# First full version of the ViT block kernel: patch embedding, focused linear attention with depthwise convolution, dense-expert FFN, on five hand-synchronised engines

A Trainium2 kernel in raw Bass, reviewed for correctness before it was run.

## The reference

~~~python
import numpy as np
import jax
import jax.numpy as jnp
def _softmax(x, axis=-1):
    return jax.nn.softmax(x, axis=axis)
def _gelu(x):
    return jax.nn.gelu(x, approximate=True)
def _silu(x):
    return jax.nn.silu(x)
def _sigmoid(x):
    return jax.nn.sigmoid(x)
def _layernorm(x, axis=-1, eps=1e-05):
    m = jnp.mean(x, axis=axis, keepdims=True)
    v = jnp.var(x, axis=axis, keepdims=True)
    return (x - m) / jnp.sqrt(v + eps)
def _scatter_add(tgt, idx, src, axis=0):
    return tgt.at[idx].add(src)
def _segment_sum(src, seg, n):
    return jax.ops.segment_sum(src, seg, n)
kernel_name = 'mk_vit_tower_cls_d1_tok_img1024_r4_96278c'
def setup_inputs(seed: int=0):
    np.random.seed(seed)
    _w = jnp.asarray
    def _rec_inputs():
        import jax
        import jax.numpy as jnp
        _rk = jax.random.key(seed)
        x = -0.00016672 + 0.999947 * jax.random.normal(jax.random.fold_in(_rk, 1), (64, 3, 96, 96), jnp.float32)
        cls_tok = 0.02 * jax.random.normal(jax.random.fold_in(_rk, 5), (1, 1, 256), jnp.float32)
        return (x, cls_tok)
    x, cls_tok = _rec_inputs()
    def _L0_tok_setup():
        import jax, jax.numpy as jnp
        import numpy as np
        B, C, H, W = (64, 3, 96, 96)
        P = 16
        HP, WP = (H // P, W // P)
        N = HP * WP
        F = C * P * P
        D = 256
        key = jax.random.key(seed)
        k1, k2, k3, k4, k5 = jax.random.split(key, 5)
        data = jax.random.normal(k1, (B, C, H, W), dtype=jnp.float32)
        lim = 1.0 / np.sqrt(F)
        W_lin = jax.random.uniform(k2, (D, F), minval=-lim, maxval=lim, dtype=jnp.float32)
        b_lin = jax.random.uniform(k3, (D,), minval=-lim, maxval=lim, dtype=jnp.float32)
        class_token = jax.random.normal(k4, (1, 1, D), dtype=jnp.float32)
        position_embeddings = jax.random.normal(k5, (1, N + 1, D), dtype=jnp.float32)
        return {'data': data, 'W_lin': W_lin, 'b_lin': b_lin, 'class_token': class_token, 'position_embeddings': position_embeddings}
    _L0_tok_all = _L0_tok_setup()
    _L0_tok_in = {k: v for k, v in _L0_tok_all.items() if k in ('W_lin', 'b_lin', 'class_token', 'position_embeddings')}
    del _L0_tok_all
    def _L0_attn_setup():
        import jax, jax.numpy as jnp
        import numpy as np
        FOCUS = 3
        EPS = 1e-06
        def _norm_last(t):
            return t / jnp.sum(t, axis=-1, keepdims=True)
        key = jax.random.key(seed)
        ks = jax.random.split(key, 6)
        B, N, C = (4, 1024, 256)
        s = 0.02
        return {'x': jax.random.normal(ks[0], (B, N, C), jnp.float32), 'w_qkv': jax.random.normal(ks[1], (3 * C, C), jnp.float32) * s, 'w_proj': jax.random.normal(ks[2], (C, C), jnp.float32) * s, 'b_proj': jax.random.normal(ks[3], (C,), jnp.float32) * s, 'w_dwc': jax.random.normal(ks[4], (C, 3), jnp.float32) * s, 'b_dwc': jax.random.normal(ks[5], (C,), jnp.float32) * s}
    _L0_attn_all = _L0_attn_setup()
    _L0_attn_in = {k: v for k, v in _L0_attn_all.items() if k in ('w_qkv', 'w_proj', 'b_proj', 'w_dwc', 'b_dwc')}
    del _L0_attn_all
    def _L0_ffn_setup():
        import jax, jax.numpy as jnp
        import numpy as np
        TEMPERATURE = 0.5
        CAPACITY_FACTOR = 1.25
        TOP_K = 1
        key = jax.random.key(seed)
        ks = jax.random.split(key, 5)
        B, S, D, H, E = (4, 512, 256, 512, 8)
        s = 0.02
        return {'x': jax.random.normal(ks[0], (B, S, D), jnp.float32), 'gate_w': jax.random.normal(ks[1], (E, D), jnp.float32) * s, 'gate_b': jnp.zeros((E,), jnp.float32), 'rms_w': jnp.ones((E,), jnp.float32), 'w1': jax.random.normal(ks[2], (E, D, H), jnp.float32) * s, 'b1': jnp.zeros((E, H), jnp.float32), 'w2': jax.random.normal(ks[3], (E, H, D), jnp.float32) * s, 'b2': jnp.zeros((E, D), jnp.float32)}
    _L0_ffn_all = _L0_ffn_setup()
    _L0_ffn_in = {k: v for k, v in _L0_ffn_all.items() if k in ('gate_w', 'gate_b', 'rms_w', 'w1', 'b1', 'w2', 'b2')}
    del _L0_ffn_all
    return {'x': x, 'cls_tok': cls_tok, 'L0_tok_W_lin': _L0_tok_in['W_lin'], 'L0_tok_b_lin': _L0_tok_in['b_lin'], 'L0_tok_class_token': _L0_tok_in['class_token'], 'L0_tok_position_embeddings': _L0_tok_in['position_embeddings'], 'L0_attn_w_qkv': _L0_attn_in['w_qkv'], 'L0_attn_w_proj': _L0_attn_in['w_proj'], 'L0_attn_b_proj': _L0_attn_in['b_proj'], 'L0_attn_w_dwc': _L0_attn_in['w_dwc'], 'L0_attn_b_dwc': _L0_attn_in['b_dwc'], 'L0_ffn_gate_w': _L0_ffn_in['gate_w'], 'L0_ffn_gate_b': _L0_ffn_in['gate_b'], 'L0_ffn_rms_w': _L0_ffn_in['rms_w'], 'L0_ffn_w1': _L0_ffn_in['w1'], 'L0_ffn_b1': _L0_ffn_in['b1'], 'L0_ffn_w2': _L0_ffn_in['w2'], 'L0_ffn_b2': _L0_ffn_in['b2']}
def reference(x, cls_tok, L0_tok_W_lin, L0_tok_b_lin, L0_tok_class_token, L0_tok_position_embeddings, L0_attn_w_qkv, L0_attn_w_proj, L0_attn_b_proj, L0_attn_w_dwc, L0_attn_b_dwc, L0_ffn_gate_w, L0_ffn_gate_b, L0_ffn_rms_w, L0_ffn_w1, L0_ffn_b1, L0_ffn_w2, L0_ffn_b2):
    import jax
    import jax.numpy as jnp
    def _L0_tok_ref(data, W_lin, b_lin, class_token, position_embeddings):
        import jax, jax.numpy as jnp
        import numpy as np
        B, C, H, W = (64, 3, 96, 96)
        P = 16
        HP, WP = (H // P, W // P)
        N = HP * WP
        F = C * P * P
        D = 256
        b = data.shape[0]
        x = data.reshape(b, C, HP, P, WP, P)
        x = x.transpose(0, 2, 4, 1, 3, 5).reshape(b, N, F)
        x = jnp.einsum('bnf,df->bnd', x, W_lin) + b_lin
        cls = jnp.broadcast_to(class_token, (b, 1, D))
        out = jnp.concatenate([cls, x], axis=1) + position_embeddings
        return out
    def _L0_attn_ref(x, w_qkv, w_proj, b_proj, w_dwc, b_dwc):
        import jax, jax.numpy as jnp
        import numpy as np
        FOCUS = 3
        EPS = 1e-06
        def _norm_last(t):
            return t / jnp.sum(t, axis=-1, keepdims=True)
        B, N, C = x.shape
        H = 16
        d = C // H
        qkv = jnp.einsum('bnc,oc->bno', x, w_qkv).reshape(B, N, 3, H, d)
        qkv = jnp.transpose(qkv, (2, 0, 3, 1, 4))
        q, k, v = (qkv[0], qkv[1], qkv[2])
        q = _norm_last(jax.nn.relu(q) + EPS)
        k = _norm_last(jax.nn.relu(k) + EPS)
        q = _norm_last(q ** FOCUS)
        k = _norm_last(k ** FOCUS)
        kv = jnp.einsum('bhnd,bhne->bhde', k, v)
        z = 1.0 / (jnp.einsum('bhnd,bhd->bhn', q, k.sum(axis=2)) + EPS)
        out = jnp.einsum('bhnd,bhde,bhn->bhne', q, kv, z)
        out = jnp.transpose(out, (0, 2, 1, 3)).reshape(B, N, C)
        xp = jnp.pad(out, ((0, 0), (1, 1), (0, 0)))
        conv = xp[:, 0:N, :] * w_dwc[:, 0] + xp[:, 1:N + 1, :] * w_dwc[:, 1] + xp[:, 2:N + 2, :] * w_dwc[:, 2] + b_dwc
        out = out + conv
        return jnp.einsum('bnc,oc->bno', out, w_proj) + b_proj
    def _L0_ffn_ref(x, gate_w, gate_b, rms_w, w1, b1, w2, b2):
        import jax, jax.numpy as jnp
        import numpy as np
        TEMPERATURE = 0.5
        CAPACITY_FACTOR = 1.25
        TOP_K = 1
        B, S, D = x.shape
        E = gate_w.shape[0]
        xf = x.reshape(-1, D)
        N = xf.shape[0]
        logits = xf @ gate_w.T + gate_b
        eps = jnp.finfo(logits.dtype).eps
        ms = jnp.mean(logits * logits, axis=-1, keepdims=True)
        logits = logits * jax.lax.rsqrt(ms + eps) * rms_w
        gates = jax.nn.softmax(logits / TEMPERATURE, axis=-1)
        g, idx = jax.lax.top_k(gates, TOP_K)
        g, idx = (g[:, 0], idx[:, 0])
        capacity = min(int(np.ceil(N * TOP_K / E * CAPACITY_FACTOR)), N)
        counts = jnp.zeros((E,), jnp.int32).at[idx].add(1)
        active = (counts > 0) & (capacity >= 1)
        mask = active[idx].astype(gates.dtype)
        masked = g * mask
        norm_g = masked / (masked + 1e-06)
        h = jax.nn.gelu(jnp.einsum('nd,edh->neh', xf, w1) + b1, approximate=False)
        y = jnp.einsum('neh,ehd->ned', h, w2) + b2
        out = (y * norm_g[:, None, None]).sum(axis=1)
        return out.reshape(B, S, D)
    h = _L0_tok_ref(x, L0_tok_W_lin, L0_tok_b_lin, L0_tok_class_token, L0_tok_position_embeddings)
    h = jnp.concatenate([jnp.broadcast_to(cls_tok, (h.shape[0], 1, h.shape[2])), h], axis=1)
    h = h + _L0_attn_ref(_layernorm(h, axis=-1), L0_attn_w_qkv, L0_attn_w_proj, L0_attn_b_proj, L0_attn_w_dwc, L0_attn_b_dwc)
    h = h + _L0_ffn_ref(_layernorm(h, axis=-1), L0_ffn_gate_w, L0_ffn_gate_b, L0_ffn_rms_w, L0_ffn_w1, L0_ffn_b1, L0_ffn_w2, L0_ffn_b2)
    return h
_drawn_inputs = setup_inputs
def setup_inputs(seed=0):
    import zlib
    import numpy as np
    out = dict(_drawn_inputs(seed))
    spreads = {'L0_ffn_gate_b': (0.0, 2.0),
     'L0_ffn_rms_w': (1.0, 0.6),
     'L0_ffn_b1': (0.0, 0.1),
     'L0_ffn_b2': (0.0, 0.1)}
    factors = {'L0_tok_b_lin': 3.157,
     'L0_attn_b_proj': 2.768,
     'L0_attn_w_dwc': 57.012,
     'L0_attn_b_dwc': 6.87,
     'L0_ffn_gate_w': 64.0,
     'cls_tok': 3.844}
    for name, (base, spread) in spreads.items():
        noise = np.random.default_rng([zlib.crc32(name.encode()), seed]).standard_normal(out[name].shape)
        drawn = base * np.exp(spread * noise) if base else spread * noise
        out[name] = jnp.asarray(drawn.astype(out[name].dtype))
    for name, factor in factors.items():
        out[name] = (out[name] * factor).astype(out[name].dtype)
    return out
~~~

## The kernel

A first version; none has passed the check yet.

The kernel computes the whole block for 64 images in eight chunks of eight, with every weight resident in SBUF. While the FFN of chunk c runs as 32 hidden steps, the attention of chunk c+1 is threaded through the same steps, and the patch embedding of chunk c+2 follows them. FFN operands are split into float32r high and low parts and multiplied in three passes. Attention drops both of the reference's normalisations of q, by folding the epsilon into an extra denominator column, and handles three images per 114-token tile through zero-spread queries and image-masked values.

~~~python
from contextlib import ExitStack
import concourse.bass as bass
from concourse import mybir
F32 = mybir.dt.float32
F32R = mybir.dt.float32r
ALU = mybir.AluOpType
ACT = mybir.ActivationFunctionType
AX = mybir.AxisListType.X
IMAGES, CHAN, SIDE, PATCH = 64, 3, 96, 16
GRID = SIDE // PATCH
PATCHES = GRID * GRID
SEQ = PATCHES + 2
D = 256
KT = D // 128
PIX = CHAN * PATCH * PATCH
PKT = PIX // 128
HEADS, HD = 16, 16
EXPERTS, HID = 8, 512
MT = EXPERTS * HID // 128
CHUNKS = 8
IMG = IMAGES // CHUNKS
TOK = IMG * SEQ
PTOK = IMG * PATCHES
TI = 3
TT = TI * SEQ
TILE0 = [0, 3, 5]
NT = len(TILE0)
HPK = 128 // HD
KVW = TI * 128 + TI
KVE = 2 * NT * KT
NUMW = 128 + HPK
ATT_EPS = 1e-6
LN_EPS = 1e-5
RMS_EPS = 1.1920928955078125e-07
GATE_SCALE = 2.0
NORM_EPS = 1e-6
GBUF = 2
SBUF_G = 3
LAG = 2
STAGES = 4
def kv_bank(j):
    return j if j < 4 else j - 2
def spread(q, t):
    ap = q[:, :, t, :]
    (pitch, parts), (k_step, k_n), _ = ap.ap
    return bass.AP(ap.tensor, ap.offset, [[pitch, parts], [k_step, k_n], [TT + SEQ, TI], [1, SEQ]])
def vit_block(nc, x_p, w_lin, w_qkv, w_proj, gate_w, w_ffn, vecs, b1, rows, consts, out):
    with ExitStack() as ctx:
        def sb(name, shape, dt=F32):
            return ctx.enter_context(nc.sbuf_tensor(name, shape, dt))
        def sem(name):
            return ctx.enter_context(nc.semaphore(name))
        ffn_hi = sb("ffn_hi", [128, MT, 512], F32R)
        ffn_lo = sb("ffn_lo", [128, MT, 512], F32R)
        lin_sb = sb("lin_sb", [128, PKT, D])
        qkv_sb = sb("qkv_sb", [128, KT, 3 * D])
        proj_sb = sb("proj_sb", [128, KT, D])
        gate_sb = sb("gate_sb", [128, KT, 128])
        NV = SEQ - 1 + 1 + 1 + 1 + 3 + 1 + EXPERTS
        vec_sb = sb("vec_sb", [128, KT, NV])
        b1_sb = sb("b1_sb", [128, MT])
        row_sb = sb("row_sb", [TT, D + 2 * EXPERTS])
        con_sb = sb("con_sb", [128, 128 + 128 + HPK + TI])
        ident = con_sb[:, 0:128]
        block_mask = con_sb[:, 128:256]
        head_mask = con_sb[:, 256:256 + HPK]
        img_mask = con_sb[0:TT, 256 + HPK:256 + HPK + TI]
        pos_raw = vec_sb[:, :, 0:SEQ - 1]
        o = SEQ - 1
        class_raw = vec_sb[:, :, o:o + 1]
        cls_raw = vec_sb[:, :, o + 1:o + 2]
        blin_raw = vec_sb[:, :, o + 2:o + 3]
        dwc = vec_sb[:, :, o + 3:o + 6]
        b_dwc = vec_sb[:, :, o + 6:o + 7]
        b2_raw = vec_sb[:, :, o + 7:o + 7 + EXPERTS]
        b_proj = row_sb[:, 0:D]
        gate_b = row_sb[:, D:D + EXPERTS]
        rms_w = row_sb[:, D + EXPERTS:D + 2 * EXPERTS]
        pos_sb = sb("pos_sb", [128, KT, PATCHES])
        w_mid = sb("w_mid", [128, KT])
        b2_sum = sb("b2_sum", [128, KT])
        neg_half = sb("neg_half", [TT, NT])
        feat_h = sb("feat_h", [128, KT, IMG, SEQ])
        tok_hb = sb("tok_hb", [TT, NT, D])
        tok_a = sb("tok_a", [TT, NT, D])
        tok_b = sb("tok_b", [TT, NT, D])
        feat_1 = sb("feat_1", [128, KT, TOK])
        feat_2 = sb("feat_2", [128, KT, TOK])
        feat_3 = sb("feat_3", [128, KT, TOK])
        x2_hi = sb("x2_hi", [128, KT, TOK], F32R)
        x2_lo = sb("x2_lo", [128, KT, TOK], F32R)
        g_hi = sb("g_hi", [128, SBUF_G, TOK], F32R)
        g_lo = sb("g_lo", [128, SBUF_G, TOK], F32R)
        q_spread = sb("q_spread", [128, KT, NT, TI * TT])
        v_masked = sb("v_masked", [TT, 2, KT, KVW])
        kvx = sb("kvx", [128, PKT * PTOK])
        kv_sb = kvx[:, 0:2 * KT * TI * NUMW].rearrange("p (b k i n) -> p b k i n", b=2, k=KT, i=TI)
        x_sb = kvx[:, :].rearrange("p (k n) -> p k n", k=PKT)
        wide = sb("wide", [128, 2 * NT * D + GBUF * TOK])
        tok_h2c = wide[0:TT, 0:NT * D].rearrange("p (t d) -> p t d", t=NT)
        tok_h2n = wide[0:TT, NT * D:2 * NT * D].rearrange("p (t d) -> p t d", t=NT)
        gel = wide[:, 2 * NT * D:].rearrange("p (b n) -> p b n", b=GBUF)
        stage = wide[:, 0:STAGES * 512].rearrange("p (s n) -> p s n", s=STAGES)
        stats = sb("stats", [TT, NT, 6])
        mean = sb("mean", [TT, NT])
        ls = sb("ls", [TT, 5, NT])
        var_e = sb("var_e", [TT, NT])
        rstd = sb("rstd", [TT, NT])
        k_sum = sb("k_sum", [TT, NT * HEADS])
        k_inv = sb("k_inv", [TT, NT * HEADS])
        z_inv = sb("z_inv", [TT, NT * HEADS])
        lg = sb("lg", [TT, 5, NT, EXPERTS])
        gs = sb("gs", [TT, 8, NT])
        gate_n = sb("gate_n", [TT, NT])
        gate_c = sb("gate_c", [TT, NT])
        ps_a = ctx.enter_context(nc.psum_tensor("ps_a", [128, 4, 512], F32))
        ps_h = ctx.enter_context(nc.psum_tensor("ps_h", [128, 2, 512], F32))
        ps_y = ctx.enter_context(nc.psum_tensor("ps_y", [128, KT, 512], F32))
        ps_tok01 = ps_a[0:TT, 0:2, :].rearrange("p b n -> p (b n)")[:, 0:NT * D].rearrange("p (t d) -> p t d", t=NT)
        ps_tok23 = ps_a[0:TT, 2:4, :].rearrange("p b n -> p (b n)")[:, 0:NT * D].rearrange("p (t d) -> p t d", t=NT)
        ps_feat01 = ps_a[:, 0:2, 0:TOK]
        ps_feat23 = ps_a[:, 2:4, 0:TOK]
        ld_small = sem("ld_small")
        ld_lin = sem("ld_lin")
        ld_x = sem("ld_x")
        ld_att = sem("ld_att")
        ld_stage = [sem(f"ld_stage{s}") for s in range(STAGES)]
        w_hi_done = sem("w_hi_done")
        w_lo_done = sem("w_lo_done")
        table = sem("table")
        zeroed_p = sem("zeroed_p")
        zeroed = sem("zeroed")
        patch_ps = sem("patch_ps")
        h_feat = sem("h_feat")
        h_tok = sem("h_tok")
        stat1 = sem("stat1")
        rstd1 = sem("rstd1")
        hb_ready = sem("hb_ready")
        xn1 = sem("xn1")
        x1_ps = sem("x1_ps")
        x1_sb = sem("x1_sb")
        q_ps = sem("q_ps")
        q_relu = sem("q_relu")
        q_sq = sem("q_sq")
        q_cube = sem("q_cube")
        kv_ps = sem("kv_ps")
        k_relu = sem("k_relu")
        k_sq = sem("k_sq")
        k_cube = sem("k_cube")
        k_total = sem("k_total")
        k_recip = sem("k_recip")
        k_norm = sem("k_norm")
        v_ready = sem("v_ready")
        kvp_ps = sem("kvp_ps")
        kvp_sb = sem("kvp_sb")
        num_ps = sem("num_ps")
        z_ready = sem("z_ready")
        o_tok = sem("o_tok")
        o_ps = sem("o_ps")
        c_mid = sem("c_mid")
        c_add = sem("c_add")
        proj_ps = sem("proj_ps")
        h2_ready = sem("h2_ready")
        stat2 = sem("stat2")
        rstd2 = sem("rstd2")
        xn2 = sem("xn2")
        x2_ps = sem("x2_ps")
        x2_f = sem("x2_f")
        logit_ps = sem("logit_ps")
        gate_v = sem("gate_v")
        gate_rms = sem("gate_rms")
        gate_t = sem("gate_t")
        x2_hi_ok = sem("x2_hi_ok")
        x2_lo_ok = sem("x2_lo_ok")
        h2_moved = sem("h2_moved")
        hid_ps = sem("hid_ps")
        gelu_ok = sem("gelu_ok")
        g_hi_ok = sem("g_hi_ok")
        g_lo_ok = sem("g_lo_ok")
        y_part = sem("y_part")
        y_feat = sem("y_feat")
        y_tok = sem("y_tok")
        out_sb = sem("out_sb")
        stored = sem("stored")
        GSTEPS = 15
        LSTEPS = NT + 7
        TABLES = KT + KT + 4 + 2 * KT
        SPLIT = 2
        feat_toks = [slice(SEQ * i, SEQ * i + TT) for i in TILE0]
        block = ctx.enter_context(nc.Block())
        @block.sync
        def _(sp):
            sp.dma_start(x_sb, x_p[0]).then_inc(ld_x, 16)
            sp.dma_start(lin_sb[:, :, :], w_lin).then_inc(ld_lin, 16)
            sp.dma_start(vec_sb[:, :, :], vecs).then_inc(ld_small, 16)
            sp.dma_start(con_sb[:, :], consts).then_inc(ld_small, 16)
            sp.dma_start(row_sb[:, :], rows).then_inc(ld_small, 16)
            sp.dma_start(b1_sb[:, :], b1).then_inc(ld_small, 16)
            sp.dma_start(qkv_sb[:, :, :], w_qkv).then_inc(ld_att, 16)
            sp.dma_start(proj_sb[:, :, :], w_proj).then_inc(ld_att, 16)
            sp.dma_start(gate_sb[:, :, :], gate_w).then_inc(ld_att, 16)
            for m in range(MT):
                if m >= STAGES:
                    sp.wait_ge(w_lo_done, m - STAGES + 1)
                sp.dma_start(stage[:, m % STAGES, :], w_ffn[m]).then_inc(ld_stage[m % STAGES], 16)
            sp.wait_ge(num_ps, NT)
            sp.dma_start(x_sb, x_p[1]).then_inc(ld_x, 16)
            def load_next(c):
                sp.wait_ge(num_ps, (c + 1) * NT + NT)
                sp.dma_start(x_sb, x_p[c + 2]).then_inc(ld_x, 16)
            def store(c):
                sp.wait_ge(out_sb, c * NT + NT)
                sp.dma_start(out[c, 0:2 * TT, :].rearrange("(t p) d -> p t d", t=2),
                             tok_b[:, 0:2, :]).then_inc(stored, 16)
                sp.dma_start(out[c, 2 * TT:TOK, :], tok_b[3 * TT - TOK:TT, 2, :]).then_inc(stored, 16)
            with sp.Fori(0, CHUNKS - 2) as c:
                load_next(c)
                store(c)
            store(CHUNKS - 2)
            store(CHUNKS - 1)
            sp.wait_ge(stored, 32 * CHUNKS)
        @block.tensor
        def _(pe):
            def patch(p, mt):
                if mt == 0:
                    pe.wait_ge(ld_x, 16 * p + 16)
                for k in range(PKT):
                    mm = pe.matmul(ps_a[:, mt, 0:PTOK], lin_sb[:, k, mt * 128:mt * 128 + 128],
                                   x_sb[:, k, :], start=(k == 0), stop=(k == PKT - 1))
                mm.then_inc(patch_ps, 1)
            def to_tok(dst, src, done):
                for t in range(NT):
                    for k in range(KT):
                        mm = pe.transpose(dst[:, t, k * 128:k * 128 + 128], src[:, k, feat_toks[t]], ident)
                mm.then_inc(done, 1)
            def to_feat(dst, src, done):
                for t in range(NT):
                    for k in range(KT):
                        mm = pe.transpose(dst[:, k, feat_toks[t]], src[:, t, k * 128:k * 128 + 128],
                                          ident[0:TT, 0:TT])
                mm.then_inc(done, 1)
            def kv_tiles(tiles):
                for t in tiles:
                    for k in range(KT):
                        mm = pe.matmul(ps_a[0:TT, 1 + t, :], feat_1[:, k, feat_toks[t]],
                                       qkv_sb[:, k, D:3 * D], start=(k == 0), stop=(k == KT - 1))
                    mm.then_inc(kv_ps, 1)
            def kv_product(a, j):
                t, k = j // KT, j % KT
                if k == 0 or j == 3:
                    pe.wait_ge(v_ready, a * NT + (NT if j >= 3 else t + 1))
                if j >= 4:
                    pe.wait_ge(kvp_sb, a * KVE + 2 * (j - 2) + 2)
                pe.matmul(ps_a[:, kv_bank(j), 0:KVW], tok_a[:, t, k * 128:k * 128 + 128],
                          v_masked[:, t % 2, k, :], start=True, stop=True).then_inc(kvp_ps, 1)
            def attend(a, s):
                if s == 0:
                    pe.wait_ge(h_feat, a * KT + KT)
                    to_tok(ps_tok01, feat_h[:, :, :, :].rearrange("p k i s -> p k (i s)"), h_tok)
                if s == 3:
                    pe.wait_ge(xn1, a * NT + NT)
                    to_feat(ps_feat23, tok_a, x1_ps)
                if s == 5:
                    pe.wait_ge(x1_sb, a + 1)
                    pe.wait_ge(hb_ready, a + 1)
                    for mt in range(KT):
                        for k in range(KT):
                            mm = pe.matmul(ps_a[:, mt, 0:TOK], qkv_sb[:, k, mt * 128:mt * 128 + 128],
                                           feat_1[:, k, :], start=(k == 0), stop=(k == KT - 1))
                    mm.then_inc(q_ps, 1)
                if s == 7:
                    pe.wait_ge(q_relu, a + 1)
                    kv_tiles([0, 1])
                if s == 8:
                    kv_tiles([2])
                if s == 12:
                    pe.wait_ge(k_norm, a + 1)
                    kv_product(a, 0)
                    kv_product(a, 1)
                    kv_product(a, 2)
                if s == 14:
                    kv_product(a, 3)
                if s == 15:
                    kv_product(a, 4)
                if s == 16:
                    kv_product(a, 5)
                if s in (16, 17, 18):
                    t = s - 16
                    pe.wait_ge(q_cube, a * NT + t + 1)
                    pe.wait_ge(kvp_sb, a * KVE + 2 * KT * (t + 1))
                    for k in range(KT):
                        for i in range(TI):
                            mm = pe.matmul(ps_a[0:TT, t, k * 256:k * 256 + NUMW],
                                           q_spread[:, k, t, i * TT:i * TT + TT],
                                           kv_sb[:, t % 2, k, i, :], start=(i == 0), stop=(i == TI - 1))
                    mm.then_inc(num_ps, 1)
                if s == 20:
                    pe.wait_ge(o_tok, a + 1)
                    to_feat(ps_feat23, tok_a, o_ps)
                if s == 23:
                    pe.wait_ge(c_add, a * 2 * KT + 2 * KT)
                    for t in range(NT):
                        for k in range(KT):
                            mm = pe.matmul(ps_tok01[:, t, :], feat_1[:, k, feat_toks[t]], proj_sb[:, k, :],
                                           start=(k == 0), stop=(k == KT - 1))
                    mm.then_inc(proj_ps, 1)
                if s == 26:
                    pe.wait_ge(xn2, a * NT + NT)
                    to_feat(ps_feat23, tok_a, x2_ps)
                if s == 28:
                    pe.wait_ge(x2_f, a + 1)
                    for t in range(NT):
                        for k in range(KT):
                            mm = pe.matmul(ps_a[0:TT, 0, t * 128:t * 128 + 128], feat_2[:, k, feat_toks[t]],
                                           gate_sb[:, k, :], start=(k == 0), stop=(k == KT - 1))
                    mm.then_inc(logit_ps, 1)
            def three_passes(dst, w_cols, m, hi, lo, first, last):
                for n, (w, x) in enumerate(((ffn_hi, hi), (ffn_lo, hi), (ffn_hi, lo))):
                    mm = pe.matmul(dst, w[:, m, w_cols], x, start=(first and n == 0), stop=(last and n == 2))
                return mm
            def hidden(c, m):
                if m == 0:
                    pe.wait_ge(x2_lo_ok, c + 1)
                if m >= 2:
                    pe.wait_ge(gelu_ok, c * MT + m - 1)
                for k in range(KT):
                    mm = three_passes(ps_h[:, m % 2, 0:TOK], slice(k * 128, k * 128 + 128), m,
                                      x2_hi[:, k, :], x2_lo[:, k, :], k == 0, k == KT - 1)
                mm.then_inc(hid_ps, 1)
            def back(c, m):
                pe.wait_ge(g_lo_ok, c * MT + m + 1)
                if m == 0:
                    pe.wait_ge(y_feat, c * KT)
                for k in range(KT):
                    mm = three_passes(ps_y[:, k, 0:TOK], slice(256 + k * 128, 256 + k * 128 + 128), m,
                                      g_hi[:, m % SBUF_G, :], g_lo[:, m % SBUF_G, :], m == 0, m == MT - 1)
                mm.then_inc(y_part, 1)
            def body(c, with_attend, with_patch):
                for m in range(MT):
                    hidden(c, m)
                    if with_attend:
                        attend(c + 1, m)
                    if m >= LAG:
                        back(c, m - LAG)
                if with_patch:
                    pe.wait_ge(gate_v, (c + 1) * GSTEPS + 1)
                    patch(c + 2, 0)
                for m in range(MT - LAG, MT):
                    back(c, m)
                if with_patch:
                    patch(c + 2, 1)
                pe.wait_ge(y_feat, c * KT + KT)
                to_tok(ps_tok23, feat_1, y_tok)
            pe.wait_ge(ld_lin, 16)
            for mt in range(KT):
                patch(0, mt)
            pe.wait_ge(ld_att, 48)
            pe.wait_ge(table, TABLES)
            pe.wait_ge(zeroed, 1)
            pe.wait_ge(ld_small, 64)
            for s in range(MT):
                attend(0, s)
            pe.wait_ge(gate_v, 1)
            for mt in range(KT):
                patch(1, mt)
            pe.wait_ge(w_lo_done, MT)
            with pe.Fori(0, CHUNKS - 2) as c:
                body(c, True, True)
            body(CHUNKS - 2, True, False)
            body(CHUNKS - 1, False, False)
        @block.scalar
        def _(act):
            def attend(a, s, c=None):
                if s == 4:
                    act.wait_ge(x1_ps, a + 1)
                    act.activation(feat_1[:, :, :], ps_feat23, ACT.Copy).then_inc(x1_sb, 1)
                if s == 6:
                    act.wait_ge(q_relu, a + 1)
                    act.activation(feat_3[:, :, :], feat_2[:, :, :], ACT.Square).then_inc(q_sq, 1)
                if s in (9, 10, 13):
                    t = {9: 0, 10: 1, 13: 2}[s]
                    if t == 0:
                        act.wait_ge(k_relu, a + 1)
                        if c is not None:
                            act.wait_ge(stored, 32 * c)
                        act.activation(tok_b[:, :, :], tok_a[:, :, :], ACT.Square).then_inc(k_sq, 1)
                    if t == 2:
                        act.wait_ge(kvp_ps, a * NT * KT + KT)
                    for i in range(TI):
                        v = act.activation(v_masked[:, t % 2, :, i * 128:i * 128 + 128],
                                           ps_a[0:TT, 1 + t, D:2 * D].rearrange("p (k e) -> p k e", k=KT),
                                           ACT.Copy, scale=img_mask[:, i:i + 1])
                    v.then_inc(v_ready, 1)
                if s == 21:
                    act.wait_ge(o_ps, a + 1)
                    for k in range(KT):
                        act.activation(feat_1[:, k, :], ps_a[:, 2 + k, 0:TOK], ACT.Identity,
                                       bias=b_dwc[:, k, :], scale=w_mid[:, k:k + 1]).then_inc(c_mid, 1)
                if s == 27:
                    act.wait_ge(x2_ps, a + 1)
                    act.activation(feat_2[:, :, :], ps_feat23, ACT.Copy).then_inc(x2_f, 1)
                if s == 31:
                    act.wait_ge(gate_v, a * GSTEPS + 8)
                    act.activation(lg[:, 2, :, :], lg[:, 1, :, :], ACT.Tanh, scale=GATE_SCALE / 2).then_inc(gate_t, 1)
            def take_over(a):
                act.wait_ge(h2_ready, a + 1)
                act.activation(tok_h2c, tok_h2n, ACT.Copy).then_inc(h2_moved, 1)
                act.wait_ge(gate_v, a * GSTEPS + GSTEPS)
                act.activation(gate_c[:, :], gate_n[:, :], ACT.Copy).then_inc(h2_moved, 1)
            def body(c, with_attend):
                for m in range(MT):
                    act.wait_ge(hid_ps, c * MT + m + 1)
                    if m >= GBUF:
                        act.wait_ge(g_lo_ok, c * MT + m - GBUF + 1)
                    act.activation(gel[:, m % GBUF, :], ps_h[:, m % 2, 0:TOK], ACT.Gelu,
                                   bias=b1_sb[:, m:m + 1]).then_inc(gelu_ok, 1)
                    if with_attend:
                        attend(c + 1, m, c)
                act.wait_ge(y_part, c * MT + MT)
                for k in range(KT):
                    act.activation(feat_1[:, k, :], ps_y[:, k, 0:TOK], ACT.Identity,
                                   bias=b2_sum[:, k:k + 1]).then_inc(y_feat, 1)
                if with_attend:
                    act.wait_ge(out_sb, c * NT + NT)
                    take_over(c + 1)
            act.wait_ge(ld_small, 64)
            act.wait_ge(table, TABLES)
            for s in range(MT):
                for m in range(SPLIT * s, min(SPLIT * s + SPLIT, MT)):
                    act.wait_ge(ld_stage[m % STAGES], 16 * (m // STAGES) + 16)
                    act.activation(ffn_hi[:, m, :], stage[:, m % STAGES, :], ACT.Copy).then_inc(w_hi_done, 1)
                attend(0, s)
            take_over(0)
            with act.Fori(0, CHUNKS - 2) as c:
                body(c, True)
            body(CHUNKS - 2, True)
            body(CHUNKS - 1, False)
        @block.vector
        def _(dve):
            def f32(ap):
                return ap.bitcast(F32)
            def layer_stats(a, src, stat):
                base = a * LSTEPS
                for t in range(NT):
                    dve.bn_stats(stats[:, t, :], src[:, t, :]).then_inc(stat, 1)
                dve.wait_ge(stat, base + NT)
                dve.tensor_tensor(ls[:, 0, :], stats[:, :, 1], stats[:, :, 4], ALU.add).then_inc(stat, 1)
                dve.tensor_tensor(ls[:, 1, :], stats[:, :, 1], stats[:, :, 4], ALU.subtract).then_inc(stat, 1)
                dve.tensor_tensor(ls[:, 2, :], stats[:, :, 2], stats[:, :, 5], ALU.add).then_inc(stat, 1)
                dve.wait_ge(stat, base + NT + 3)
                dve.tensor_tensor(ls[:, 3, :], ls[:, 1, :], ls[:, 1, :], ALU.mult).then_inc(stat, 1)
                dve.tensor_scalar(ls[:, 4, :], ls[:, 2, :], 1.0 / D, LN_EPS, ALU.mult, ALU.add).then_inc(stat, 1)
                dve.tensor_scalar(mean[:, :], ls[:, 0, :], 0.5, None, ALU.mult).then_inc(stat, 1)
                dve.wait_ge(stat, base + NT + 6)
                dve.scalar_tensor_tensor(out=var_e[:, :], in0=ls[:, 3, :], scalar=0.25, in1=ls[:, 4, :],
                                         op0=ALU.mult, op1=ALU.add).then_inc(stat, 1)
            def normalise(a, src, done):
                for t in range(NT):
                    dve.tensor_scalar(tok_a[:, t, :], src[:, t, :], mean[:, t:t + 1], rstd[:, t:t + 1],
                                      ALU.subtract, ALU.mult).then_inc(done, 1)
            def kv_evacuate(a, j):
                t, k = j // KT, j % KT
                dve.wait_ge(kvp_ps, a * NT * KT + j + 1)
                if j == 2 * KT:
                    dve.wait_ge(num_ps, a * NT + 1)
                ps = ps_a[:, kv_bank(j), 0:KVW]
                dve.tensor_tensor(kv_sb[:, t % 2, k, :, 0:128],
                                  ps[:, 0:TI * 128].rearrange("p (i e) -> p i e", i=TI),
                                  block_mask.unsqueeze(1).to_broadcast([128, TI, 128]), ALU.mult).then_inc(kvp_sb, 1)
                dve.scalar_tensor_tensor(out=kv_sb[:, t % 2, k, :, 128:NUMW],
                                         in0=ps[:, TI * 128:TI * 128 + TI].unsqueeze(2).to_broadcast([128, TI, HPK]),
                                         scalar=ATT_EPS,
                                         in1=head_mask.unsqueeze(1).to_broadcast([128, TI, HPK]),
                                         op0=ALU.add, op1=ALU.mult).then_inc(kvp_sb, 1)
            def attend(a, s):
                heads = lambda ap: ap.rearrange("p t (h e) -> p (t h) e", e=HD)
                if s == 1:
                    dve.wait_ge(h_tok, a + 1)
                    layer_stats(a, ps_tok01, stat1)
                    dve.tensor_tensor(tok_hb[:, :, :], ps_tok01,
                                      b_proj.unsqueeze(1).to_broadcast([TT, NT, D]), ALU.add).then_inc(hb_ready, 1)
                if s == 2:
                    dve.wait_ge(rstd1, a + 1)
                    normalise(a, ps_tok01, xn1)
                if s == 6:
                    dve.wait_ge(q_ps, a + 1)
                    dve.tensor_scalar(feat_2[:, :, :], ps_feat01, 0.0, ATT_EPS, ALU.max, ALU.add).then_inc(q_relu, 1)
                if s == 7:
                    dve.wait_ge(q_sq, a + 1)
                    for t in range(NT):
                        dve.tensor_tensor(spread(q_spread, t),
                                          feat_3[:, :, feat_toks[t]].rearrange("p k (i s) -> p k i s", i=TI),
                                          feat_2[:, :, feat_toks[t]].rearrange("p k (i s) -> p k i s", i=TI),
                                          ALU.mult).then_inc(q_cube, 1)
                if s == 9:
                    dve.wait_ge(kv_ps, a * NT + NT)
                    dve.tensor_scalar(tok_a[:, :, :], ps_a[0:TT, 1:4, 0:D], 0.0, ATT_EPS,
                                      ALU.max, ALU.add).then_inc(k_relu, 1)
                if s == 10:
                    dve.wait_ge(k_sq, a + 1)
                    dve.tensor_tensor(tok_b[:, :, :], tok_b[:, :, :], tok_a[:, :, :], ALU.mult).then_inc(k_cube, 1)
                    dve.wait_ge(k_cube, a + 1)
                    dve.tensor_reduce(k_sum[:, :], heads(tok_b[:, :, :]), AX, ALU.add).then_inc(k_total, 1)
                if s == 11:
                    dve.wait_ge(k_total, a + 1)
                    dve.reciprocal(k_inv[:, :], k_sum[:, :]).then_inc(k_recip, 1)
                    dve.wait_ge(k_recip, a + 1)
                    dve.tensor_tensor(heads(tok_a[:, :, :]), heads(tok_b[:, :, :]),
                                      k_inv[:, :].unsqueeze(2).to_broadcast([TT, NT * HEADS, HD]),
                                      ALU.mult).then_inc(k_norm, 1)
                if s == 13:
                    for j in (0, 1, 2):
                        kv_evacuate(a, j)
                if s == 15:
                    kv_evacuate(a, 3)
                if s == 17:
                    for j in (4, 5):
                        kv_evacuate(a, j)
                if s == 19:
                    dve.wait_ge(num_ps, a * NT + NT)
                    halves = ps_a[0:TT, 0:NT, :].rearrange("p t (k n) -> p (t k) n", k=KT)
                    z = z_inv[:, :].rearrange("p (g h) -> p g h", h=HPK)
                    dve.reciprocal(z, halves[:, :, 128:NUMW]).then_inc(z_ready, 1)
                    dve.wait_ge(z_ready, a + 1)
                    dve.tensor_tensor(tok_a[:, :, :].rearrange("p t (k h e) -> p (t k) h e", k=KT, e=HD),
                                      halves[:, :, 0:128].rearrange("p g (h e) -> p g h e", e=HD),
                                      z.unsqueeze(3).to_broadcast([TT, NT * KT, HPK, HD]), ALU.mult).then_inc(o_tok, 1)
                if s == 21:
                    o_img = ps_feat23.rearrange("p k (i s) -> p k i s", s=SEQ)
                    c_img = feat_1[:, :, :].rearrange("p k (i s) -> p k i s", s=SEQ)
                    for side in range(2):
                        for k in range(KT):
                            dst = c_img[:, k, :, 1:SEQ] if side == 0 else c_img[:, k, :, 0:SEQ - 1]
                            src = o_img[:, k, :, 0:SEQ - 1] if side == 0 else o_img[:, k, :, 1:SEQ]
                            if side == 0:
                                dve.wait_ge(c_mid, a * KT + k + 1)
                            else:
                                dve.wait_ge(c_add, a * 2 * KT + k + 1)
                            dve.scalar_tensor_tensor(out=dst, in0=src, scalar=dwc[:, k, 2 * side:2 * side + 1],
                                                     in1=dst, op0=ALU.mult, op1=ALU.add).then_inc(c_add, 1)
                if s == 24:
                    dve.wait_ge(proj_ps, a + 1)
                    dve.wait_ge(h2_moved, 2 * a)
                    dve.wait_ge(hb_ready, a + 1)
                    dve.tensor_tensor(tok_h2n, ps_tok01, tok_hb[:, :, :], ALU.add).then_inc(h2_ready, 1)
                    dve.wait_ge(h2_ready, a + 1)
                    layer_stats(a, tok_h2n, stat2)
                if s == 25:
                    dve.wait_ge(rstd2, a + 1)
                    normalise(a, tok_h2n, xn2)
                if s == 29:
                    dve.wait_ge(logit_ps, a + 1)
                    logits = ps_a[0:TT, 0, 0:NT * 128].rearrange("p (t n) -> p t n", t=NT)[:, :, 0:EXPERTS]
                    dve.tensor_tensor(lg[:, 0, :, :], logits,
                                      gate_b.unsqueeze(1).to_broadcast([TT, NT, EXPERTS]), ALU.add).then_inc(gate_v, 1)
                    dve.wait_ge(gate_v, a * GSTEPS + 1)
                    dve.tensor_tensor(lg[:, 1, :, :], lg[:, 0, :, :], lg[:, 0, :, :], ALU.mult).then_inc(gate_v, 1)
                    dve.wait_ge(gate_v, a * GSTEPS + 2)
                    dve.tensor_reduce(gs[:, 0, :], lg[:, 1, :, :], AX, ALU.add).then_inc(gate_v, 1)
                    dve.wait_ge(gate_v, a * GSTEPS + 3)
                    dve.tensor_scalar(gs[:, 1, :], gs[:, 0, :], 1.0 / EXPERTS, RMS_EPS,
                                      ALU.mult, ALU.add).then_inc(gate_v, 1)
                if s == 30:
                    dve.wait_ge(gate_rms, a + 1)
                    dve.tensor_tensor(lg[:, 3, :, :], lg[:, 0, :, :],
                                      gs[:, 2, :].unsqueeze(2).to_broadcast([TT, NT, EXPERTS]),
                                      ALU.mult).then_inc(gate_v, 1)
                    dve.wait_ge(gate_v, a * GSTEPS + 5)
                    dve.tensor_tensor(lg[:, 4, :, :], lg[:, 3, :, :],
                                      rms_w.unsqueeze(1).to_broadcast([TT, NT, EXPERTS]), ALU.mult).then_inc(gate_v, 1)
                    dve.wait_ge(gate_v, a * GSTEPS + 6)
                    dve.tensor_reduce(gs[:, 3, :], lg[:, 4, :, :], AX, ALU.max).then_inc(gate_v, 1)
                    dve.wait_ge(gate_v, a * GSTEPS + 7)
                    dve.tensor_tensor(lg[:, 1, :, :], lg[:, 4, :, :],
                                      gs[:, 3, :].unsqueeze(2).to_broadcast([TT, NT, EXPERTS]),
                                      ALU.subtract).then_inc(gate_v, 1)
            def gate_end(a):
                dve.wait_ge(gate_t, a + 1)
                dve.tensor_scalar(lg[:, 0, :, :], lg[:, 2, :, :], 1.0, None, ALU.add).then_inc(gate_v, 1)
                dve.tensor_scalar(lg[:, 3, :, :], lg[:, 2, :, :], -1.0, 1.0, ALU.mult, ALU.add).then_inc(gate_v, 1)
                dve.wait_ge(gate_v, a * GSTEPS + 10)
                dve.reciprocal(lg[:, 4, :, :], lg[:, 3, :, :]).then_inc(gate_v, 1)
                dve.wait_ge(gate_v, a * GSTEPS + 11)
                dve.tensor_tensor(lg[:, 1, :, :], lg[:, 0, :, :], lg[:, 4, :, :], ALU.mult).then_inc(gate_v, 1)
                dve.wait_ge(gate_v, a * GSTEPS + 12)
                dve.tensor_reduce(gs[:, 4, :], lg[:, 1, :, :], AX, ALU.add).then_inc(gate_v, 1)
                dve.wait_ge(gate_v, a * GSTEPS + 13)
                dve.tensor_scalar(gs[:, 5, :], gs[:, 4, :], NORM_EPS, 1.0, ALU.mult, ALU.add).then_inc(gate_v, 1)
                dve.wait_ge(gate_v, a * GSTEPS + 14)
                dve.reciprocal(gate_n[:, :], gs[:, 5, :]).then_inc(gate_v, 1)
            def split_input(a, running):
                dve.wait_ge(x2_f, a + 1)
                if running:
                    dve.wait_ge(hid_ps, a * MT)
                dve.tensor_copy(x2_hi[:, :, :], feat_2[:, :, :]).then_inc(x2_hi_ok, 1)
                dve.wait_ge(x2_hi_ok, a + 1)
                dve.tensor_tensor(x2_lo[:, :, :], feat_2[:, :, :], f32(x2_hi[:, :, :]),
                                  ALU.subtract).then_inc(x2_lo_ok, 1)
            def add_position(p):
                for k in range(KT):
                    dve.wait_ge(patch_ps, p * KT + k + 1)
                    dve.tensor_tensor(feat_h[:, k, :, 2:SEQ],
                                      ps_a[:, k, 0:PTOK].rearrange("p (i s) -> p i s", i=IMG),
                                      pos_sb[:, k, :].unsqueeze(1).to_broadcast([128, IMG, PATCHES]),
                                      ALU.add).then_inc(h_feat, 1)
            def body(c, with_attend, with_patch):
                for m in range(MT):
                    dve.wait_ge(gelu_ok, c * MT + m + 1)
                    if m >= SBUF_G:
                        dve.wait_ge(y_part, c * MT + m - SBUF_G + 1)
                    dve.tensor_copy(g_hi[:, m % SBUF_G, :], gel[:, m % GBUF, :]).then_inc(g_hi_ok, 1)
                    dve.wait_ge(g_hi_ok, c * MT + m + 1)
                    dve.tensor_tensor(g_lo[:, m % SBUF_G, :], gel[:, m % GBUF, :], f32(g_hi[:, m % SBUF_G, :]),
                                      ALU.subtract).then_inc(g_lo_ok, 1)
                    if with_attend:
                        attend(c + 1, m)
                if with_attend:
                    split_input(c + 1, True)
                    gate_end(c + 1)
                if with_patch:
                    add_position(c + 2)
                dve.wait_ge(y_tok, c + 1)
                dve.wait_ge(h2_moved, 2 * c + 2)
                dve.wait_ge(stored, 32 * c)
                for t in range(NT):
                    dve.scalar_tensor_tensor(out=tok_b[:, t, :], in0=ps_tok23[:, t, :], scalar=gate_c[:, t:t + 1],
                                             in1=tok_h2c[:, t, :], op0=ALU.mult, op1=ALU.add).then_inc(out_sb, 1)
            dve.wait_ge(ld_small, 64)
            for k in range(KT):
                dve.tensor_scalar(pos_sb[:, k, :], pos_raw[:, k, 1:SEQ - 1], blin_raw[:, k, :], None,
                                  ALU.add).then_inc(table, 1)
            for k in range(KT):
                dve.tensor_scalar(feat_h[:, k, :, 1], class_raw[:, k, :].to_broadcast([128, IMG]),
                                  pos_raw[:, k, 0:1], None, ALU.add).then_inc(table, 1)
            dve.tensor_copy(feat_h[:, 0, :, 0], cls_raw[:, 0, :].to_broadcast([128, IMG])).then_inc(table, 1)
            dve.tensor_copy(feat_h[:, 1, :, 0], cls_raw[:, 1, :].to_broadcast([128, IMG])).then_inc(table, 1)
            dve.tensor_scalar(w_mid[:, :], dwc[:, :, 1], 1.0, None, ALU.add).then_inc(table, 1)
            dve.tensor_reduce(b2_sum[:, :], b2_raw, AX, ALU.add).then_inc(table, 1)
            for b in range(2):
                for k in range(KT):
                    dve.tensor_copy(v_masked[:, b, k, TI * 128:KVW], img_mask).then_inc(table, 1)
            dve.wait_ge(table, TABLES)
            dve.wait_ge(zeroed, 1)
            add_position(0)
            for s in range(MT):
                for m in range(SPLIT * s, min(SPLIT * s + SPLIT, MT)):
                    dve.wait_ge(w_hi_done, m + 1)
                    dve.tensor_tensor(ffn_lo[:, m, :], stage[:, m % STAGES, :], f32(ffn_hi[:, m, :]),
                                      ALU.subtract).then_inc(w_lo_done, 1)
                attend(0, s)
            split_input(0, False)
            gate_end(0)
            add_position(1)
            with dve.Fori(0, CHUNKS - 2) as c:
                body(c, True, True)
            body(CHUNKS - 2, True, False)
            body(CHUNKS - 1, False, False)
        @block.gpsimd
        def _(pool):
            pool.memset(q_spread[:, :, :, :], 0.0).then_inc(zeroed_p, 1)
            pool.memset(neg_half[:, :], -0.5).then_inc(zeroed_p, 1)
            pool.wait_ge(zeroed_p, 2)
            pool.sem_inc(zeroed, 1)
            def powers(a):
                pool.wait_ge(stat1, a * LSTEPS + LSTEPS)
                pool.tensor_tensor(rstd[:, :], var_e[:, :], neg_half[:, :], ALU.pow).then_inc(rstd1, 1)
                pool.wait_ge(stat2, a * LSTEPS + LSTEPS)
                pool.tensor_tensor(rstd[:, :], var_e[:, :], neg_half[:, :], ALU.pow).then_inc(rstd2, 1)
                pool.wait_ge(gate_v, a * GSTEPS + 4)
                pool.tensor_tensor(gs[:, 2, :], gs[:, 1, :], neg_half[:, :], ALU.pow).then_inc(gate_rms, 1)
            powers(0)
            with pool.Fori(1, CHUNKS) as a:
                powers(a)
def kernel(**inputs):
    import numpy as np
    import concourse.bacc as bacc
    from concourse.bass_utils import run_bass_kernel_spmd
    g = {n: np.asarray(v) for n, v in inputs.items()}
    def rows_on_partitions(w):
        return w.reshape(-1, 128, w.shape[-1]).transpose(1, 0, 2)
    x = g["x"].reshape(CHUNKS, IMG, CHAN, GRID, PATCH, GRID, PATCH).transpose(0, 2, 4, 6, 1, 3, 5)
    x = x.reshape(CHUNKS, PKT, 128, PTOK).transpose(0, 2, 1, 3)
    gate = np.zeros((D, 128), g["L0_ffn_gate_w"].dtype)
    gate[:, :EXPERTS] = g["L0_ffn_gate_w"].T
    w1 = g["L0_ffn_w1"].transpose(1, 0, 2).reshape(KT, 128, MT, 128).transpose(2, 1, 0, 3).reshape(MT, 128, D)
    w2 = g["L0_ffn_w2"].reshape(MT, 128, D)
    vecs = np.concatenate([g["L0_tok_position_embeddings"][0].T, g["L0_tok_class_token"][0].T, g["cls_tok"][0].T,
                           g["L0_tok_b_lin"][:, None], g["L0_attn_w_dwc"], g["L0_attn_b_dwc"][:, None],
                           g["L0_ffn_b2"].T], axis=1)
    rows = np.concatenate([g["L0_attn_b_proj"], g["L0_ffn_gate_b"], g["L0_ffn_rms_w"]])
    heads = np.arange(128) // HD
    consts = np.concatenate([np.eye(128), heads[:, None] == heads[None, :],
                             heads[:, None] == np.arange(HPK)[None, :],
                             np.arange(128)[:, None] // SEQ == np.arange(TI)[None, :]], axis=1).astype(np.float32)
    sent = {
        "x_p": x,
        "w_lin": rows_on_partitions(g["L0_tok_W_lin"].T),
        "w_qkv": rows_on_partitions(g["L0_attn_w_qkv"].T),
        "w_proj": rows_on_partitions(g["L0_attn_w_proj"].T),
        "gate_w": rows_on_partitions(gate),
        "w_ffn": np.concatenate([w1, w2], axis=2),
        "vecs": rows_on_partitions(vecs),
        "b1": g["L0_ffn_b1"].reshape(MT, 128).T,
        "rows": np.broadcast_to(rows, (TT, rows.size)),
        "consts": consts,
    }
    nc = bacc.Bacc("TRN2", target_bir_lowering=False, num_devices=1)
    sent = {n: np.ascontiguousarray(v) for n, v in sent.items()}
    args = {n: nc.dram_tensor(n, v.shape, mybir.dt.from_np(v.dtype), kind="ExternalInput").ap() for n, v in sent.items()}
    out = nc.dram_tensor("out", (IMAGES, SEQ, D), F32, kind="ExternalOutput").ap()
    vit_block(nc, out=out.rearrange("(c i) s d -> c (i s) d", c=CHUNKS), **args)
    r = run_bass_kernel_spmd(nc, [sent], core_ids=[0])
    return r.results[0]["out"]
~~~

## The check

The check is the build for the chip, then a run in the instruction-level simulator with its race detector on. The run must end, and the outputs must be finite and agree with the reference within bounds. The ways it can end:

A. it passes
B. a data race: two accesses to the same memory (SBUF, PSUM or DRAM) that nothing orders, a PSUM bank conflict among them
C. a semaphore race: a wait that different increments can meet, or an increment or clear that is not ordered with a wait and can change what the wait sees
D. deadlock or hang: instructions wait on each other for ever, whether the build finds the cycle, the simulator stops, or the run times out
E. NaN or inf turns up in an output or on the way
F. wrong values: finite, but they differ from the reference by more than the check allows
G. a read of memory that was never written or still holds another tile's data, or an access out of bounds
H. the build refuses the kernel: no space, an operand or instruction that the hardware rules do not allow, or a check of the builder such as low-precision accumulation
I. the chip stops the program with an error

## The review, before the run

**Space.** Summing the SBUF tensors gives 211,784 bytes per partition, about 212,030 with 32-byte padding. The Trainium skill's SBUF page leaves about 208 KiB (212,992), so it fits with under 1 KiB spare. PSUM is 4+2+2 = 8 banks.

**Banks of `ps_a`.** This is the densest reuse.
- The kv tiles sit in banks 1 to 3. Products go to banks 0,1,2,3,2,3 through `kv_bank`.
- Product 3 overwrites the bank holding v of tile 2. It waits for `v_ready` a*3+3, and `k_norm` covers the DVE read.
- Products 4 and 5 wait for `kvp_sb` +6 and +8, which are the evacuations of products 2 and 3.
- The numerators wait for +4, +8 and +12, so banks 0, 1 and 2 are drained first.
- In step 21 DVE reads bank 2+k only after `c_mid` k+1, while ACT may be on the other bank.
- `patch(c + 2, 0)` waits for `gate_v` (c+1)*15+1, the logits read. `to_tok(ps_tok23…)` follows `x2_f`.
- No two engines meet in a bank.

**Accumulation groups.** `ps_y` keeps one open group per bank. Numerators, logits and projection close one group before the next starts in that bank, so a clear of written bits hurts nothing.

**Aliased SBUF.**
- `kvx` holds x and kv. The x load waits for `num_ps` of the chunk, and kv writes follow `kvp_ps`, which comes after the patch matmuls in PE order.
- `wide` holds the stages, h2 and gel. All 32 weight splits end by step 15, and h2n is written at step 24. PE waits for `w_lo_done` 32 before hidden steps lead to gel.
- `tok_b` is attention scratch and store source. ACT waits for `stored` 32*c and DVE waits for it again before the output.

**Counts.**
- `table` is 2+2+4+4 = 12.
- `LSTEPS` is 3+3+3+1 = 10.
- `gate_v` gets 4+4+7 = 15.
- `kvp_sb` is 12 per chunk.
- `h2_moved` is 2 per chunk and reaches 16 for the last wait.
- `stored` is 32 per chunk and ends at 256.
- Each counter has one incrementing engine or one completed DMA group at a time.

**Trip boundaries.** `hidden` with m=0,1 has no gelu wait, but `back(c,31)` already waited for all `g_lo_ok`. Reuse of gel and g_hi in the next trip follows through `hid_ps` and `gelu_ok`. `split_input` waits for `hid_ps` a*32 before rewriting x2.

**Deadlock.** At each step ACT and DVE do their FFN or weight work before attention. PE waits only on earlier attention steps. ACT step 6 waits on DVE step 6, which needs only gelu 6. SP issues store c-1 before it blocks on load c. At the tail, `add_position`, `y_tok`, `out_sb` and `take_over` form a chain without a cycle.

**Same-engine reads.** The skill's VectorE page says its drain does not protect a read after write. Waits cover LN, k cube, z, h2, every dependent gate step, convolution sides and high/low splits. The feat_2 reuse is covered through ACT's `q_sq`.

**Layouts.** Pixel order is (C,P,P) on both sides. Tiles start at images 0, 3 and 5. Image 5 is computed twice with equal values, and the store skips rows 0 to 37 of the third tile. `spread` steps 152 = 114+38, and its last element is 341 of 342. Every v_masked column is written. DVE patterns have at most three free dimensions and at most one PSUM tensor.

**Numerics.** q³ scaling cancels because the column holds ksum+eps. exp(2u) = (1+tanh u)/(1−tanh u) with u ≤ 0 is safe. An all-zero head gives 1e-18, well inside fp32. Summing b2 before the gate is exact algebra.

**Least trust.** The hand use of `bn_stats` assumes fields 2 and 5 are count times variance. GpSimd `ALU.pow`, ACT Copy with a per-partition scale and the thin SBUF margin also rest on the builder. No line shown contradicts them.

Chances: A 0.66, B 0.08, C 0.03, D 0.04, E 0.02, F 0.05, G 0.02, H 0.09, I 0.01.

Forecast: A.

## The result

The version passed the check.

## Why

The run settles that this version builds, ends, and gives finite outputs within the bounds with the race detector on. No earlier try and no run with a part left out is shown. The orderings below are read from the code, and every slip named is not run.

**Banks 0 to 3.** Two kv products share bank 2, and two share bank 3. `pe.wait_ge(kvp_sb, a * KVE + 2 * (j - 2) + 2)` makes product 4 wait for +6, the two evacuations of each of products 0 to 2, and product 5 wait for +8. Without the final `+ 2`, product 4 would wait only for +4. PE could then write bank 2 while DVE still reads product 2, a conflict that nothing orders. The numerators wait for +4, +8 and +12, so banks 0, 1 and 2 are drained first.

**Double buffers.** The third tile reuses buffer 0. For `v_masked`, ACT waits for `kvp_ps` a*6+2, so products 0 and 1 have read it. For `kv_sb`, DVE waits at j = 4 for `num_ps` a*3+1, so the first numerator has read it.

**Order on the sync queue.** In a loop trip `load_next(c)` stands before `store(c)`. The load waits for `num_ps` of chunk c+1, produced in the middle of `body(c)`. The store waits for `out_sb`, produced at the end of `body(c)`. On DVE, `add_position(c + 2)` stands before the output loop and needs the patch matmuls, which need that load. With the two calls swapped, SP would wait in the store for `out_sb`, DVE would wait before its output loop for `patch_ps`, and PE would wait for a load behind the store. That is a deadlock.

**Carried h2 and gate.** `act.wait_ge(out_sb, c * NT + NT)` stands before `take_over(c + 1)`, so chunk c has read `tok_h2c` and `gate_c` before they change. In the other direction, DVE waits for `h2_moved` 2*a before it rewrites `tok_h2n`. The same wait protects `gate_n`, which is rewritten later in DVE order. Eight takeovers give 16, which the last trip asks for.

**`tok_b`.** It is both attention scratch and store source. ACT's square and DVE's output loop each wait for `stored` 32*c, and each chunk's two stores add 32. DVE's wait also keeps two chunks' stores from sharing the semaphore in flight.

**Three images per tile.** `spread` steps 152, that is 114 + 38, so row block i of `q_spread` holds only image i's columns and the cleared zeros stay zero. With a step of TT, each image would land at the first 38 rows of its block, and rows 38 to 113 of the tile would be left with a denominator of zero.

**Numerics.** The unnormalised q scales numerator and denominator alike. The epsilon holds because the column is ksum + eps. The three passes keep every product except low times low. The check's agreement supports the `bn_stats` fields: a variance not multiplied by its count would change each normalised row by a large factor.

**Not settled.** With one expert chosen, the gate is 1/(1 + 1e-6·S), where S is a sum of eight terms of at most 1. It lies within about 8e-6 of 1, so a finite mistake in the logits or the RMS, or one in the softmax that leaves every term between 0 and 1, could hardly show. The bounds are not printed, so the numeric margin is unknown.

## On a chip

A simulator pass does not show the silicon's results for `Gelu` and `Tanh`, which the Trainium skill's page "ScalarE: Activation LUTs" describes as table fits with per-function error budgets. The rounding of float32r in the high and low split, and GpSimd `ALU.pow`, are also open on a chip, and nothing shown covers them.

## The review in hindsight

The forecast was right. What decided it was counting the reuse of `ps_a` with numbers, product by product through `kv_bank`, and checking each counter's total: 12 for `table`, 15 per chunk for `gate_v`, 16 for `h2_moved`, 256 for `stored`. The SBUF sum of 211,784 bytes said that the tensors fit with a thin margin, and the build bore it out.

Three places were thinner than they read. "ACT step 6 waits on DVE step 6, which needs only gelu 6" is too short. At that step DVE also waits for `y_part` and for `q_ps`, which PE issues at its step 5 after waiting for `x1_sb` and `hb_ready`. The conclusion stands, because all of these come from earlier steps, but the sentence did not show it.

The deadlock paragraph named the store of the previous chunk. It left out the order within one trip, `load_next(c)` before `store(c)`, which is what keeps the loop alive.

The numerics paragraph checked that the gate formula is safe but not how much it matters. Since the gate is almost exactly 1, passing says little about the values on that path.

## What to carry to other kernels

When several products share few PSUM banks, write down for each write which evacuation count it must wait for, and compare that number with the wait. When one queue carries both the load of a later chunk and the store of the current one, check which of the two is needed earlier in the trip and that it is issued first. Before taking a pass as proof of a sub-path, work out how far that path can move the output; here the gate scales the FFN term by a factor within one part in 100,000 of 1.
